# A change to a kernel

A Trainium2 kernel in raw Bass. Each change is traced through the code before it is run; then its result is given, and at the end why.

## The inputs

From the reference program:

~~~python
kernel_name = 'mk_recurrent_d1_jaxref_r4_831326'
_drawn_inputs = setup_inputs
def setup_inputs(seed: int=0):
    np.random.seed(seed)
    _w = jnp.asarray
    def _L0_attn_setup():
        import jax, jax.numpy as jnp
        import numpy as np
        from math import sqrt
        EMBED_DIM = 256
        NUM_HEADS = 16
        HEAD_DIM = EMBED_DIM // NUM_HEADS
        CAUSAL = True
        key = jax.random.key(seed)
        ks = jax.random.split(key, 5)
        B, S, E = (2, 512, EMBED_DIM)
        x = jax.random.normal(ks[0], (B, S, E), dtype=jnp.float32)
        scale = 1.0 / sqrt(E)
        Wq = jax.random.normal(ks[1], (E, E), dtype=jnp.float32) * scale
        Wk = jax.random.normal(ks[2], (E, E), dtype=jnp.float32) * scale
        Wv = jax.random.normal(ks[3], (E, E), dtype=jnp.float32) * scale
        Wo = jax.random.normal(ks[4], (E, E), dtype=jnp.float32) * scale
        return {'x': x, 'Wq': Wq, 'Wk': Wk, 'Wv': Wv, 'Wo': Wo}
    _L0_attn_in = _L0_attn_setup()
    def _L0_ffn_setup():
        import jax, jax.numpy as jnp
        import numpy as np
        DIM = 256
        HIDDEN = 768
        SCALE = 1.0 / 127.0
        def _dequant(w_int, dtype):
            return w_int.astype(dtype) * jnp.asarray(SCALE, dtype)
        key = jax.random.key(seed)
        k_x, k_g, k_u, k_d = jax.random.split(key, 4)
        x = jax.random.normal(k_x, (4, 512, DIM), dtype=jnp.float32)
        w_gate = jax.random.randint(k_g, (HIDDEN, DIM), -127, 128, dtype=jnp.int32)
        w_up = jax.random.randint(k_u, (HIDDEN, DIM), -127, 128, dtype=jnp.int32)
        w_down = jax.random.randint(k_d, (DIM, HIDDEN), -127, 128, dtype=jnp.int32)
        return {'x': x, 'w_gate': w_gate, 'w_up': w_up, 'w_down': w_down}
    _L0_ffn_in = _L0_ffn_setup()
    _d = {'L0_attn_x': _L0_attn_in['x'], 'L0_attn_Wq': _L0_attn_in['Wq'], 'L0_attn_Wk': _L0_attn_in['Wk'], 'L0_attn_Wv': _L0_attn_in['Wv'], 'L0_attn_Wo': _L0_attn_in['Wo'], 'L0_ffn_w_gate': _L0_ffn_in['w_gate'], 'L0_ffn_w_up': _L0_ffn_in['w_up'], 'L0_ffn_w_down': _L0_ffn_in['w_down']}
    _x0 = _d['L0_attn_x']
    _d['L0_attn_x'] = jax.random.normal(jax.random.fold_in(jax.random.key(seed), 1), (16, 512, 256), dtype=_x0.dtype)
    del _x0
    return _d
def setup_inputs(seed=0):
    import zlib
    import numpy as np
    out = dict(_drawn_inputs(seed))
    spreads = {}
    factors = {}
    for name, (base, spread) in spreads.items():
        noise = np.random.default_rng([zlib.crc32(name.encode()), seed]).standard_normal(out[name].shape)
        drawn = base * np.exp(spread * noise) if base else spread * noise
        out[name] = jnp.asarray(drawn.astype(out[name].dtype))
    for name, factor in factors.items():
        out[name] = (out[name] * factor).astype(out[name].dtype)
    return out
~~~

## The kernel

This version passes the check below.

~~~python
import concourse.bass as bass
from concourse import mybir
from contextlib import ExitStack
FP32, F32R, BF16, INT32 = mybir.dt.float32, mybir.dt.float32r, mybir.dt.bfloat16, mybir.dt.int32
ACT = mybir.ActivationFunctionType
ALU = mybir.AluOpType
AX = mybir.AxisListType
P = 128
B, S, E = 16, 512, 256
H = 16
D = E // H
F = 768
KT = E // P
FT = F // P
TT = S // P
PAIRS = H // 2
HALF = 2 * P
STACK = 64
MROW = 3
VW = D + 1
SCALE_W = 1.0 / 127.0
SCALE_S = 1.0 / D ** 0.5
EPS = 1e-5
MASKED = -3.0e38
COUNT = dict(
    f_tr=1, f_qk=4, f_v=2, f_gg=FT, f_gu=FT, f_dn=2, f_op=2, f_mt=2, f_sm=22, f_st=20, f_pv=12,
    d_ln=3, d_rs=1, d_rc=2, d_xn=1, d_xh=1, d_xl=1, d_qh=4, d_ql=4, d_v=2, d_t=FT, d_a=FT, d_h=FT,
    d_hh=FT, d_hl=FT, d_t2=2, d_g=2, d_y=2, d_fin=2, d_nmh=2, d_nml=2, d_sm=22, d_ex=20,
    d_mk=20, d_ov=4, d_on=2, d_oh=2, d_ol=2)
MAXIMA = [(i, range(j, j + together)) for first in (0, PAIRS // 2) for i, together in ((0, 4), (1, 2), (2, 1), (3, 1))
          for j in range(first, first + PAIRS // 2, together)]
PIECES = [[(0, 0, 0)], [(1, 0, 0)], [(0, 1, 0), (0, 3, 384)], [(1, 1, 0), (1, 3, 384)], [(0, 2, 0), (1, 2, 256)]]
RELEASED = dict(tr="d_xl", qk="d_ql", v="d_v", gu="d_h", dn="d_g", op="d_y", mt="d_nml", sm="d_sm", st="d_ex")
WIDTH = dict(tr=2, qk=1, v=1, gu=2, dn=1, op=1, mt=1, sm=2, mk=2, st=2)
RING = 7
def table(text):
    units = [u.split() for u in text.split(",")]
    return [(kind, int(ahead), int(k), tuple(range(int(at[0]), int(at[0]) + WIDTH[kind])) if at else ()) for kind, ahead, k, *at in units]
HEAD = table("""
    wt 0 0, wt 0 1, la 0 0, lb 0 0, tr 0 0 5, qk 0 0 2, qk 0 1 6, ls 0 0, ls 0 1, qk 0 2 4, ls 0 2, sm 0 0 0, mk 0 0 0,
    sm 0 1 4, mk 0 1 4, wt 0 2, wt 0 3, wt 0 4, wt 0 5, wt 0 6, fl 0 0, fl 0 1, if 0 0, gu 0 0 0, sm 0 2 2, sm 0 3 0,
    mk 0 2 2, ld 1 0, mk 0 3 0, gu 0 1 5, qk 0 3 3, ls 0 3, v 0 0 2, sm 0 4 0, mk 0 4 0, sm 0 5 5, mk 0 5 5, sm 0 6 0,
    mk 0 6 0, sm 0 7 2, hs 0 0, mk 0 7 2, sm 0 8 2, la 1 0, mk 0 8 2, gu 0 2 0, sm 0 9 5, hs 0 1, hs 0 2, mk 0 9 5,
    sm 0 10 0, mk 0 10 0, lb 1 0, sm 0 11 5, sm 0 12 0, mk 0 11 5, mk 0 12 0, dn 0 0 2, gu 0 3 3, mt 0 0 0, gu 0 4 5, hs 0 3,
    v 0 1 4, sm 0 13 5, sm 0 14 0, mk 0 13 5, mk 0 14 0, gu 0 5 2, hs 0 4, tr 1 0 5, sm 0 15 0, mk 0 15 0, sm 0 16 3, hs 0 5,
    st 0 0 5, mk 0 16 3, qk 1 0 2, st 0 1 0, st 0 2 4, qk 1 1 6, sm 0 17 0, st 0 3 4, sm 0 18 2, ls 1 0, mk 0 17 0,
    mk 0 18 2, ls 1 1, pv 0 0, sm 0 19 4, sm 0 20 0, pv 0 1, st 0 4 2, mk 0 19 4, mk 0 20 0, dn 0 1 6, st 0 5 2, qk 1 2 4,
    st 0 6 0, st 0 7 5, sm 0 21 2, mk 0 21 2, pv 0 2, ls 1 2, sm 1 0 0, mk 1 0 0, sm 1 1 4, st 0 8 2, pv 0 3, mk 1 1 4,
    gu 1 0 0, mt 0 1 6, st 0 9 4, pv 0 4, sm 1 2 2, sm 1 3 0, mk 1 2 2, ld 2 0, mk 1 3 0, gu 1 1 5, qk 1 3 3, ls 1 3,
    v 1 0 2, st 0 10 5, sm 1 4 0, mk 1 4 0, st 0 11 0, st 0 12 2, sm 1 5 5, mk 1 5 5, pv 0 5, od 0 0, sm 1 6 0, mk 1 6 0,
    st 0 13 5, sm 1 7 2, hs 1 0, mk 1 7 2, pv 0 6, st 0 14 0, st 0 15 4, sm 1 8 2, pv 0 7, la 2 0, mk 1 8 2, gu 1 2 0,
    sm 1 9 5, st 0 16 3, hs 1 1, pv 0 8, hs 1 2, mk 1 9 5, sm 1 10 0, st 0 17 3, mk 1 10 0, lb 2 0, pv 0 9, sm 1 11 5,
    sm 1 12 0, st 0 18 3, mk 1 11 5, or 0 0, ob 0 0, mk 1 12 0, zr 0 0, dn 1 0 2, gu 1 3 3, mt 1 0 0, gu 1 4 5, hs 1 3,
    st 0 19 1, v 1 1 4, sm 1 13 5, on 0 0, sm 1 14 0, mk 1 13 5, mk 1 14 0, gu 1 5 2, hs 1 4, tr 2 0 5, pv 0 10, pv 0 11,
    sm 1 15 0, mk 1 15 0, sm 1 16 3, os 0 0, hs 1 5""")
PERIOD = table("""
    st 0 0 5, od -1 1, mk 0 16 3, qk 1 0 2, st 0 1 0, st 0 2 4, qk 1 1 6, sm 0 17 0, st 0 3 4, sm 0 18 2, ls 1 0, mk 0 17 0,
    mk 0 18 2, ls 1 1, or -1 1, pv 0 0, xr -1 0, sm 0 19 4, ob -1 1, sm 0 20 0, pv 0 1, st 0 4 2, mk 0 19 4, mk 0 20 0,
    dn 0 1 6, st 0 5 2, qk 1 2 4, st 0 6 0, st 0 7 5, sm 0 21 2, mk 0 21 2, pv 0 2, on -1 1, ls 1 2, sm 1 0 0, mk 1 0 0,
    sm 1 1 4, st 0 8 2, pv 0 3, mk 1 1 4, gu 1 0 0, mt 0 1 6, os -1 1, st 0 9 4, pv 0 4, sm 1 2 2, sm 1 3 0, mk 1 2 2,
    ld 2 0, mk 1 3 0, gu 1 1 5, qk 1 3 3, ls 1 3, v 1 0 2, st 0 10 5, sm 1 4 0, mk 1 4 0, op -1 0 4, st 0 11 0, st 0 12 2,
    sm 1 5 5, mk 1 5 5, pv 0 5, od 0 0, sm 1 6 0, mk 1 6 0, st 0 13 5, sm 1 7 2, hs 1 0, mk 1 7 2, pv 0 6, st 0 14 0,
    st 0 15 4, sm 1 8 2, pv 0 7, la 2 0, mk 1 8 2, gu 1 2 0, sm 1 9 5, st 0 16 3, hs 1 1, pv 0 8, hs 1 2, mk 1 9 5,
    sm 1 10 0, st 0 17 3, mk 1 10 0, op -1 1 2, lb 2 0, pv 0 9, sm 1 11 5, sm 1 12 0, st 0 18 3, mk 1 11 5, or 0 0, ob 0 0,
    mk 1 12 0, zr 0 0, dn 1 0 2, gu 1 3 3, mt 1 0 0, gu 1 4 5, hs 1 3, st 0 19 1, v 1 1 4, sm 1 13 5, on 0 0, sm 1 14 0,
    mk 1 13 5, mk 1 14 0, gu 1 5 2, hs 1 4, tr 2 0 5, pv 0 10, pv 0 11, sm 1 15 0, mk 1 15 0, sm 1 16 3, os 0 0, hs 1 5""")
TAIL = table("""
    st 0 0 5, od -1 1, mk 0 16 3, st 0 1 0, st 0 2 4, sm 0 17 0, st 0 3 4, sm 0 18 2, mk 0 17 0, mk 0 18 2, or -1 1, pv 0 0,
    xr -1 0, sm 0 19 4, ob -1 1, sm 0 20 0, pv 0 1, st 0 4 2, mk 0 19 4, mk 0 20 0, dn 0 1 6, st 0 5 2, st 0 6 0, st 0 7 5,
    sm 0 21 2, mk 0 21 2, pv 0 2, on -1 1, st 0 8 2, pv 0 3, mt 0 1 6, os -1 1, st 0 9 4, pv 0 4, st 0 10 5, op -1 0 4,
    st 0 11 0, st 0 12 2, pv 0 5, od 0 0, st 0 13 5, pv 0 6, st 0 14 0, st 0 15 4, pv 0 7, st 0 16 3, pv 0 8, st 0 17 3,
    op -1 1 2, pv 0 9, st 0 18 3, or 0 0, ob 0 0, zr 0 0, st 0 19 1, on 0 0, pv 0 10, pv 0 11, os 0 0, od 0 1, or 0 1,
    xr 0 0, ob 0 1, on 0 1, os 0 1, op 0 0 4, op 0 1 2""")
BRANCH = [kind for kind, *_ in HEAD].index("if")
def build(nc, x, wqT, wkT, wvT, woT, wgT, wuT, wdT, out, scratch_o, scratch_r):
    with ExitStack() as ctx:
        def sb(name, shape, dt=FP32):
            return ctx.enter_context(nc.sbuf_tensor(name, shape, dt))
        def sem(name):
            return ctx.enter_context(nc.semaphore(name))
        W = {w: [sb(f"w{w}_{part}", [P, k, n]) for part in ("hi", "lo")]
             for w, k, n in (("k", KT, E), ("q", KT, E), ("v", KT, E), ("g", KT, F), ("u", KT, F), ("d", FT, E), ("o", KT, E))}
        XR = sb("x_again", [P, TT, E])
        XIN = sb("x_in", [P, TT, E])
        STATS = sb("stats", [P, TT, 6])
        MV = sb("mv", [P, TT, 2])
        VAR = sb("var", [P, TT])
        RSTD = sb("rstd", [P, TT])
        MINUS_HALF = sb("minus_half", [P, TT])
        XT = [sb(f"xt_{part}", [P, KT, S]) for part in ("hi", "lo")]
        QKP = [sb(f"qk_{part}", [P, 4, S]) for part in ("hi", "lo")]
        QS = [sb(f"q_stack{i}", [P, PAIRS, S]) for i in range(2)]
        KS = [sb(f"k_stack{i}", [P, PAIRS, S]) for i in range(2)]
        V = [sb(f"v{i}", [P, TT, H, VW]) for i in range(2)]
        MX = sb("row_max", [P, 2, P])
        NM = [sb(f"neg_max_{part}", [64, P]) for part in ("hi", "lo")]
        PR = sb("probs", [P, 4, 2, 512])
        O = sb("o", [P, 2, S])
        OC = sb("o_compact", [P, S])
        SUMS = sb("sums", [64, 64])
        RSUMS = sb("sum_reciprocals", [64, 64])
        RDEN = sb("o_reciprocals", [P, S])
        OT = [sb(f"o_{part}", [P, KT, S]) for part in ("hi", "lo")]
        T = sb("tanh", [P, 2, 2 * HALF])
        HF = sb("h", [P, 2, 2 * HALF])
        HT = [sb(f"h_{part}", [P, FT, HALF]) for part in ("hi", "lo")]
        GATES = sb("gates", [P, 2, TT, E])
        LOW = sb("low_parts", [P, 4])
        LOW1 = sb("low_parts_all", [1, 1])
        FLAG = sb("low_parts_used", [1, 1], INT32)
        IDF = sb("identity", [P, P])
        IDB = sb("identity_bf16", [P, P], BF16)
        MASK = sb("causal_mask", [P, 4, P], BF16)
        ZERO = sb("zeros", [P, 512], BF16)
        PS = ctx.enter_context(nc.psum_tensor("bank", [P, RING, 512], FP32))
        PVB = ctx.enter_context(nc.psum_tensor("values", [P, 512], FP32))
        sems = {name: sem(name) for name in COUNT}
        s_flag = sem("s_flag")
        s_const, s_fixed = sem("s_const"), sem("s_fixed")
        s_w = {w: sem(f"s_w{w}") for w in W}
        c_wf, c_wh, c_wl = sem("c_wf"), sem("c_wh"), sem("c_wl")
        s_xr, s_sum, s_rst = sem("s_xr"), sem("s_sum"), sem("s_rst")
        s_x, s_out, s_zero, s_rows = sem("s_x"), sem("s_out"), sem("s_zero"), sem("s_rows")
        s_m = [sem(f"s_m{i}") for i in range(2)]
        s_stack = [sem(f"s_stack{i}") for i in range(4)]
        s_ost = [sem(f"s_ost{i}") for i in range(2)]
        s_oc = [sem(f"s_oc{i}") for i in range(2)]
        def r(ap):
            return ap.bitcast(F32R)
        def both(banks):
            return PS[:, banks[0]:banks[0] + 2, :]
        def nth(name, beta, k):
            return beta * COUNT[name] + k + 1
        def wait(e, s, value):
            if value > 0:
                e.wait_ge(s, value)
        def after(e, name, beta, k):
            wait(e, sems[name], nth(name, beta, k))
        def signal(ins, name):
            ins.then_inc(sems[name], 1)
        def parts_product(dst, lhs, rhs, start, stop, parts=((0, 0), (0, 1), (1, 0))):
            for j, (a, b) in enumerate(parts):
                last = nc.tensor.matmul(dst, r(lhs[a]), r(rhs[b]), start=start and j == 0,
                                        stop=stop and j == len(parts) - 1)
            return last
        def weights_split(e, beta, w):
            if beta == 0:
                wait(e, c_wl, ORDER.index(w) + 1)
        short = [False]
        def u_ld(en, e, beta, par, k, banks, prev):
            if en == "sp":
                after(e, "f_tr", beta - 1, 0)
                e.dma_start(XIN[:], x[beta].rearrange("(t p) e -> p t e", p=P)).then_inc(s_x, 16)
        def u_xr(en, e, beta, par, k, banks, prev):
            if en == "sp":
                wait(e, s_out, 32 * beta)
                e.dma_start(XR[:], x[beta].rearrange("(t p) e -> p t e", p=P)).then_inc(s_xr, 16)
        def u_la(en, e, beta, par, k, banks, prev):
            if en == "dve":
                wait(e, s_x, 16 * (beta + 1))
                for t in range(TT):
                    last = e.bn_stats(STATS[:, t, :], XIN[:, t, :])
                signal(last, "d_ln")
                after(e, "d_ln", beta, 0)
                for t in range(TT):
                    last = e.bn_aggr(MV[:, t, :], STATS[:, t, :])
                signal(last, "d_ln")
                after(e, "d_ln", beta, 1)
                signal(e.tensor_scalar_add(VAR[:], MV[:, :, 1], EPS), "d_ln")
            elif en == "pool":
                after(e, "d_ln", beta, 2)
                signal(e.tensor_tensor(RSTD[:], VAR[:], MINUS_HALF[:], ALU.pow), "d_rs")
        def u_lb(en, e, beta, par, k, banks, prev):
            if en == "dve":
                after(e, "d_rs", beta, 0)
                for t in range(TT):
                    last = e.tensor_scalar(XIN[:, t, :], XIN[:, t, :], MV[:, t, 0:1], RSTD[:, t:t + 1],
                                           ALU.subtract, ALU.mult)
                signal(last, "d_xn")
        def u_tr(en, e, beta, par, k, banks, prev):
            if en == "pe":
                after(e, "d_xn", beta, 0)
                prev(e)
                for kt in range(KT):
                    for t in range(TT):
                        last = e.transpose(PS[:, banks[kt], t * P:(t + 1) * P], XIN[:, t, kt * P:(kt + 1) * P], IDF[:])
                signal(last, "f_tr")
            elif en == "act":
                after(e, "f_tr", beta, 0)
                signal(e.activation(r(XT[0][:]), both(banks), ACT.Copy), "d_xh")
            elif en == "dve":
                after(e, "d_xh", beta, 0)
                signal(e.tensor_tensor(r(XT[1][:]), both(banks), XT[0][:], ALU.subtract), "d_xl")
        def u_qk(en, e, beta, par, k, banks, prev):
            w, m = "kqkq"[k], k // 2
            if en == "pe":
                after(e, "d_xl", beta, 0)
                weights_split(e, beta, w)
                prev(e)
                for t in range(KT):
                    last = parts_product(PS[:, banks[0], :], [part[:, t, m * P:(m + 1) * P] for part in W[w]],
                                         [part[:, t, :] for part in XT], t == 0, t == KT - 1)
                signal(last, "f_qk")
            elif en == "act":
                after(e, "f_qk", beta, k)
                wait(e, s_stack[k], 48 * beta)
                signal(e.activation(r(QKP[0][:, k, :]), PS[:, banks[0], :], ACT.Copy), "d_qh")
            elif en == "dve":
                after(e, "d_qh", beta, k)
                signal(e.tensor_tensor(r(QKP[1][:, k, :]), PS[:, banks[0], :], QKP[0][:, k, :], ALU.subtract), "d_ql")
        def u_ls(en, e, beta, par, k, banks, prev):
            if en == "sp":
                m = k // 2
                after(e, "d_ql", beta, k)
                half = slice(m * PAIRS // 2, (m + 1) * PAIRS // 2)
                stack, order = ((KS[par], (0, 0, 1)), (QS[par], (0, 1, 0)))[k % 2]
                for n, part in enumerate(order):
                    e.dma_start(stack[n:P:4, half, :], QKP[part][:, k, :]).then_inc(s_stack[k], 16)
        def u_v(en, e, beta, par, k, banks, prev):
            if en == "pe":
                weights_split(e, beta, "v")
                prev(e)
                for j in range(2):
                    t = 2 * k + j
                    for kt in range(KT):
                        last = parts_product(PS[:, banks[0], j * E:(j + 1) * E], [part[:, kt, t * P:(t + 1) * P] for part in XT],
                                             [part[:, kt, :] for part in W["v"]], kt == 0, kt == KT - 1)
                signal(last, "f_v")
            elif en == "act":
                after(e, "f_v", beta, k)
                if beta < 2:
                    e.wait_ge(s_const, 11)
                signal(e.activation(V[par][:, 2 * k:2 * k + 2, :, 0:D].rearrange("p t h d -> p (t h) d"),
                                    PS[:, banks[0], :].rearrange("p (h d) -> p h d", d=D), ACT.Copy), "d_v")
        def u_gu(en, e, beta, par, k, banks, prev):
            half, pair = divmod(k, FT // 2)
            if en == "pe":
                weights_split(e, beta, "u")
                prev(e)
                for w, n in zip("gu", banks):
                    for i in range(2):
                        f = 2 * pair + i
                        for kt in range(KT):
                            last = parts_product(PS[:, n, i * HALF:(i + 1) * HALF],
                                                 [part[:, kt, f * P:(f + 1) * P] for part in W[w]],
                                                 [part[:, kt, half * HALF:(half + 1) * HALF] for part in XT],
                                                 kt == 0, kt == KT - 1, ((0, 0), (0, 1), (1, 0))[:2 if short[0] else 3])
                    signal(last, "f_gg" if w == "g" else "f_gu")
            elif en == "act":
                after(e, "f_gg", beta, k)
                after(e, "d_h", beta, k - 2)
                signal(e.activation(T[:, k % 2, :], PS[:, banks[0], :], ACT.Tanh, scale=0.5 * SCALE_W), "d_t")
            elif en == "dve":
                slot = k % 2
                after(e, "d_t", beta, k)
                signal(e.scalar_tensor_tensor(out=T[:, slot, :], in0=T[:, slot, :], scalar=1.0, in1=PS[:, banks[0], :],
                                              op0=ALU.add, op1=ALU.mult), "d_a")
                after(e, "f_gu", beta, k)
                after(e, "d_a", beta, k)
                after(e, "d_hl", beta, k - 2)
                signal(e.scalar_tensor_tensor(out=HF[:, slot, :], in0=PS[:, banks[1], :], scalar=0.5 * SCALE_W * SCALE_W,
                                              in1=T[:, slot, :], op0=ALU.mult, op1=ALU.mult), "d_h")
        def u_hs(en, e, beta, par, k, banks, prev):
            f, slot = 2 * (k % (FT // 2)), k % 2
            if en == "act":
                if k == FT // 2:
                    after(e, "f_dn", beta, 0)
                after(e, "d_h", beta, k)
                signal(e.activation(r(HT[0][:, f:f + 2, :]).rearrange("p f s -> p (f s)"), HF[:, slot, :], ACT.Copy), "d_hh")
            elif en == "pool":
                after(e, "d_hh", beta, k)
                signal(e.tensor_tensor(r(HT[1][:, f:f + 2, :]).rearrange("p f s -> p (f s)"), HF[:, slot, :],
                                       HT[0][:, f:f + 2, :].rearrange("p f s -> p (f s)"), ALU.subtract), "d_hl")
        def gate(par, k):
            return GATES[:, par, 2 * k:2 * k + 2, :].rearrange("p t e -> p (t e)")
        def u_dn(en, e, beta, par, k, banks, prev):
            if en == "pe":
                after(e, "d_hl", beta, FT // 2 * (k + 1) - 1)
                weights_split(e, beta, "d")
                prev(e)
                for j in range(2):
                    for f in range(FT):
                        last = parts_product(PS[:, banks[0], j * E:(j + 1) * E], [part[:, f, j * P:(j + 1) * P] for part in HT],
                                             [part[:, f, :] for part in W["d"]], f == 0, f == FT - 1,
                                             ((0, 0), (1, 0), (0, 1))[:2 if short[0] else 3])
                signal(last, "f_dn")
            elif en == "act":
                after(e, "f_dn", beta, k)
                after(e, "d_fin", beta - 2, k)
                signal(e.activation(gate(par, k), PS[:, banks[0], :], ACT.Tanh, scale=0.5 * SCALE_W), "d_t2")
            elif en == "dve":
                after(e, "d_t2", beta, k)
                signal(e.scalar_tensor_tensor(out=gate(par, k), in0=gate(par, k), scalar=1.0, in1=PS[:, banks[0], :],
                                              op0=ALU.add, op1=ALU.mult), "d_g")
        def u_sm(en, e, beta, par, k, banks, prev):
            i, pairs = MAXIMA[k]
            keys, half = P * (i + 1), k // (len(MAXIMA) // 2)
            if en == "pe":
                if k % (len(MAXIMA) // 2) == 0:
                    for which in range(2):
                        wait(e, s_stack[2 * half + which], 48 * (beta + 1))
                    if half == 0 and beta < 2:
                        e.wait_ge(s_rows, 64)
                    elif half == 0:
                        wait(e, s_zero, 16 * (beta - 1))
                prev(e)
                for j, pair in enumerate(pairs):
                    for parity, n in enumerate(banks):
                        low = 64 * parity
                        nc.tensor.matmul(PS[:, n, j * keys:(j + 1) * keys],
                                         r(QS[par][low:low + STACK, pair, i * P:(i + 1) * P]),
                                         r(KS[par][low:low + STACK, pair, 0:keys]), start=j == 0, stop=False,
                                         skip_group_check=True)
        def u_mk(en, e, beta, par, k, banks, prev):
            i, pairs = MAXIMA[k]
            keys, n, half = P * (i + 1), len(pairs), k // (len(MAXIMA) // 2)
            if en == "pe":
                for m in banks:
                    scores = PS[:, m, 0:n * keys].rearrange("p (n t) -> p n t", n=n)
                    last = nc.tensor.matmul(scores[:, :, i * P:keys], IDB[:], MASK[:, 0:n, :], start=False, stop=True,
                                            skip_group_check=True)
                signal(last, "f_sm")
            elif en == "dve":
                after(e, "f_sm", beta, k)
                if beta == 0:
                    e.wait_ge(s_const, 12)
                at = pairs[0] % (PAIRS // 2)
                rows = MX[:, half, 32 * half:32 * half + 32].rearrange("p (b n i) -> p b n i", b=2, i=TT)[:, :, at:at + n, i]
                scores = PS[:, banks[0]:banks[0] + 2, 0:n * keys].rearrange("p b (n t) -> p b n t", n=n)
                signal(e.tensor_reduce(rows, scores, axis=AX.X, op=ALU.max), "d_sm")
        def u_mt(en, e, beta, par, k, banks, prev):
            half = slice(32 * k, 32 * k + 32)
            if en == "pe":
                prev(e, ("sm", len(MAXIMA) // 2 * (k + 1) - 1))
                signal(e.transpose(PS[:, banks[0], 0:P], MX[:, k, :], IDF[:]), "f_mt")
            elif en == "act":
                after(e, "f_mt", beta, k)
                wait(e, s_m[k], 32 * beta)
                signal(e.activation(r(NM[0][half, :]), PS[half, banks[0], 0:P], ACT.Copy, scale=-1.0), "d_nmh")
            elif en == "dve":
                after(e, "d_nmh", beta, k)
                signal(e.scalar_tensor_tensor(out=r(NM[1][half, :]), in0=PS[half, banks[0], 0:P], scalar=-1.0, in1=NM[0][half, :],
                                              op0=ALU.mult, op1=ALU.subtract), "d_nml")
            elif en == "sp":
                after(e, "d_nml", beta, k)
                for part in range(2):
                    e.dma_start(QS[par][MROW + 32 * part:P:64, 4 * k:4 * k + 4, :].rearrange("o a (i s) -> o (a i) s", i=TT),
                                NM[part][half, :]).then_inc(s_m[k], 16)
        def u_zr(en, e, beta, par, k, banks, prev):
            if en == "sp":
                after(e, "f_st", beta, 19)
                e.dma_start(QS[par][MROW:P:32, :, :].rearrange("p a (i s) -> p (a i) s", i=2),
                            ZERO[0:4, :].bitcast(FP32).rearrange("p (o s) -> p o s", o=1).to_broadcast([4, 2 * PAIRS, 256]))\
                 .then_inc(s_zero, 16)
        def u_st(en, e, beta, par, k, banks, prev):
            g, kind = divmod(k, len(PIECES))
            if en == "pe":
                if k % 10 == 0:
                    wait(e, s_m[k // 10], 32 * (beta + 1))
                prev(e)
                for cp, j, at in PIECES[kind]:
                    for parity, n in enumerate(banks):
                        low, pair, w = 64 * parity, 2 * g + cp, S - j * P
                        last = nc.tensor.matmul(PS[:, n, at:at + w], r(KS[par][low:low + STACK, pair, j * P:(j + 1) * P]),
                                                r(QS[par][low:low + STACK, pair, j * P:S]), start=True, stop=True)
                signal(last, "f_st")
            elif en == "act":
                before, kind_before = divmod(k - 4, len(PIECES))
                after(e, "f_pv", beta, 3 * before + kind_before // 2)
                after(e, "f_st", beta, k)
                signal(e.activation(PR[:, k % 4, :, :], both(banks), ACT.Exp, scale=SCALE_S), "d_ex")
            elif en == "pool":
                after(e, "d_ex", beta, k)
                for starts in (((0, 2, 512),), ((0, 2, 512),), ((0, 2, 512), (384, 2, 512)),
                               ((0, 2, 512), (384, 2, 512)), ((0, 4, 256),))[kind]:
                    at, many, apart = starts
                    diag = PR[:, k % 4, :, :].rearrange("p b s -> p (b s)").rearrange("p (m s) -> p m s", s=apart)[:, :, at:at + P]
                    last = e.affine_select(out=diag, in_=diag, compare_op=ALU.is_ge, fill=0.0, base=0,
                                           pattern=[[0, many], [1, P]], channel_multiplier=-1)
                signal(last, "d_mk")
        def u_pv(en, e, beta, par, k, banks, prev):
            g, part = divmod(k, 3)
            if en == "pe":
                if k == 0:
                    after(e, "d_v", beta, 1)
                if part == 0:
                    after(e, "d_ov", beta, g - 1)
                after(e, "d_mk", beta, 5 * g + (1, 3, 4)[part])
                for n in range((1, 2, 1)[part]):
                    for cp in range(2):
                        kind = (cp, 2 + cp, 4)[part]
                        j, at = ((0, 0), ((1, 0), (3, 384))[n], (2, 256 * cp))[part]
                        for parity in range(2):
                            c = 2 * cp + parity
                            last = nc.tensor.matmul(PVB[32 * c:32 * c + VW, j * P:S], V[par][:, j, 4 * g + c, :],
                                                    PR[:, (5 * g + kind) % 4, parity, at:at + S - j * P], start=part == 0, stop=part == 2)
                signal(last, "f_pv")
            elif en == "act" and part == 2:
                wait(e, s_ost[g % 2], 32 * beta + 16 * (g // 2))
                after(e, "f_pv", beta, k)
                signal(e.activation(O[:, g % 2, :], PVB[:], ACT.Copy), "d_ov")
            elif en == "sp" and part == 2:
                wait(e, s_oc[g // 2], 32 * beta)
                after(e, "d_ov", beta, g)
                e.dma_start(scratch_o[g * P:(g + 1) * P, :], O[:, g % 2, :]).then_inc(s_ost[g % 2], 16)
        def heads8(k):
            return scratch_o[k * 2 * P:(k + 1) * 2 * P, :].rearrange("(h r) s -> h r s", r=32)
        def u_od(en, e, beta, par, k, banks, prev):
            if en == "sp":
                for m in range(2):
                    wait(e, s_ost[m], 32 * beta + 16 * (k + 1))
                after(e, "d_ol", beta, k - 1)
                e.dma_start(SUMS[:], heads8(k)[:, D, :].rearrange("h (a s) -> h a s", s=64)).then_inc(s_sum, 16)
                e.dma_start(OC[:], heads8(k)[:, 0:D, :]).then_inc(s_oc[k], 16)
        def u_or(en, e, beta, par, k, banks, prev):
            if en == "dve":
                wait(e, s_sum, 32 * beta + 16 * (k + 1))
                signal(e.reciprocal(RSUMS[:], SUMS[:]), "d_rc")
            elif en == "sp":
                after(e, "d_rc", beta, k)
                e.dma_start(scratch_r[k].rearrange("h (a s) -> (h a) s", s=64), RSUMS[:]).then_inc(s_rst, 16)
        def u_ob(en, e, beta, par, k, banks, prev):
            if en == "sp":
                wait(e, s_rst, 32 * beta + 16 * (k + 1))
                if beta == 0:
                    e.wait_ge(s_rows, 64)
                e.dma_start(RDEN[:], scratch_r[k].rearrange("h (o s) -> h o s", o=1).to_broadcast([8, D, S])).then_inc(s_oc[k], 16)
        def u_on(en, e, beta, par, k, banks, prev):
            if en == "pool":
                wait(e, s_oc[k], 32 * (beta + 1))
                signal(e.tensor_tensor(OC[:], OC[:], RDEN[:], ALU.mult), "d_on")
        def u_os(en, e, beta, par, k, banks, prev):
            if en == "act":
                after(e, "d_on", beta, k)
                signal(e.activation(r(OT[0][:, k, :]), OC[:], ACT.Copy), "d_oh")
            elif en == "dve":
                after(e, "d_oh", beta, k)
                signal(e.tensor_tensor(r(OT[1][:, k, :]), OC[:], OT[0][:, k, :], ALU.subtract), "d_ol")
        def u_op(en, e, beta, par, k, banks, prev):
            if en == "pe":
                after(e, "d_ol", beta, 1)
                prev(e)
                for j in range(2):
                    t = 2 * k + j
                    for kt in range(KT):
                        last = parts_product(PS[:, banks[0], j * E:(j + 1) * E], [part[:, kt, t * P:(t + 1) * P] for part in OT],
                                             [part[:, kt, :] for part in W["o"]], kt == 0, kt == KT - 1)
                signal(last, "f_op")
            elif en == "dve":
                after(e, "f_op", beta, k)
                signal(e.scalar_tensor_tensor(out=gate(par, k), in0=PS[:, banks[0], :], scalar=0.5 * SCALE_W,
                                              in1=gate(par, k), op0=ALU.mult, op1=ALU.mult), "d_y")
            elif en == "pool":
                after(e, "d_y", beta, k)
                if k == 0:
                    wait(e, s_xr, 16 * (beta + 1))
                rows = XR[:, 2 * k:2 * k + 2, :].rearrange("p t e -> p (t e)")
                signal(e.tensor_tensor(rows, gate(par, k), rows, ALU.add), "d_fin")
            elif en == "sp":
                after(e, "d_fin", beta, k)
                e.dma_start(out[beta].rearrange("(t p) e -> p t e", p=P)[:, 2 * k:2 * k + 2, :],
                            XR[:, 2 * k:2 * k + 2, :]).then_inc(s_out, 16)
        def u_wt(en, e, beta, par, k, banks, prev):
            w, src, stage = WEIGHTS[k]
            if en == "act":
                if src.dtype == FP32:
                    e.wait_ge(s_w[w], 16)
                else:
                    e.wait_ge(c_wf, "gud".index(w) + 1)
                e.activation(r(W[w][0][:]).rearrange("p t n -> p (t n)"), stage, ACT.Copy).then_inc(c_wh, 1)
            elif en == "dve":
                if src.dtype == FP32:
                    e.wait_ge(s_w[w], 16)
                e.wait_ge(c_wh, k + 1)
                e.tensor_tensor(r(W[w][1][:]).rearrange("p t n -> p (t n)"), stage,
                                W[w][0][:].rearrange("p t n -> p (t n)"), ALU.subtract).then_inc(c_wl, 1)
            elif en == "pool" and src.dtype != FP32:
                e.wait_ge(s_w[w], 16)
                e.tensor_copy(stage, stage.bitcast(INT32)).then_inc(c_wf, 1)
        def u_if(en, e, beta, par, k, banks, prev):
            pass
        def u_fl(en, e, beta, par, k, banks, prev):
            if en == "dve" and k == 0:
                e.wait_ge(c_wl, len(W))
                for i, w in enumerate("gud"):
                    e.tensor_reduce(LOW[:, i:i + 1], W[w][1][:].rearrange("p t n -> p (t n)"), axis=AX.X, op=ALU.max,
                                    apply_absolute_value=True).then_inc(s_flag, 1)
                e.wait_ge(s_flag, 3)
                e.tensor_reduce(LOW[:, 3:4], LOW[:, 0:3], axis=AX.X, op=ALU.max).then_inc(s_flag, 1)
            elif en == "dve":
                e.wait_ge(s_flag, 5)
                e.tensor_reduce(LOW1[:], PVB[0:1, 0:P], axis=AX.X, op=ALU.max).then_inc(s_flag, 1)
                e.wait_ge(s_flag, 6)
                e.tensor_scalar(FLAG[:], LOW1[:], 0.0, None, ALU.is_gt).then_inc(s_flag, 1)
            elif en == "pe" and k == 1:
                e.wait_ge(s_flag, 4)
                e.transpose(PVB[0:1, 0:P], LOW[:, 3:4], IDF[:]).then_inc(s_flag, 1)
        UNIT = dict(wt=u_wt, ld=u_ld, xr=u_xr, la=u_la, lb=u_lb, tr=u_tr, qk=u_qk, ls=u_ls, v=u_v, gu=u_gu, hs=u_hs,
                    fl=u_fl, dn=u_dn, sm=u_sm, mk=u_mk, mt=u_mt, zr=u_zr, st=u_st, pv=u_pv, od=u_od, ob=u_ob, on=u_on, os=u_os, op=u_op)
        UNIT["or"], UNIT["if"] = u_or, u_if
        def step(en, e, b, units, users):
            for kind, ahead, k, banks in units:
                def prev(e, *also, banks=banks, beta=b + ahead):
                    latest = {u[0]: u for u in sorted([users[n] for n in banks if n in users] + [(kind, beta, k) for kind, k in also])}
                    for last, last_beta, last_k in latest.values():
                        after(e, RELEASED[last], last_beta, last_k)
                UNIT[kind](en, e, b + ahead, (b + ahead) % 2, k, banks, prev)
                if kind in RELEASED:
                    users.update((n, (kind, b + ahead, k)) for n in banks)
        stage_p = PR[:].rearrange("p a b c -> p (a b c)")
        stage_g = GATES[:].rearrange("p a t e -> p (a t e)")
        WEIGHTS = [
            ("k", wkT, stage_p[:, 0:512]), ("q", wqT, stage_p[:, 512:1024]), ("g", wgT, stage_p[:, 1024:2560]),
            ("u", wuT, stage_p[:, 2560:4096]), ("v", wvT, stage_g[:, 1536:2048]), ("o", woT, OC[:]), ("d", wdT, stage_g[:, 0:1536])]
        ORDER = [w for w, *_ in WEIGHTS]
        def later_steps(en, e, users):
            step(en, e, 0, HEAD[BRANCH + 1:], users)
            for b in range(1, B - 1):
                step(en, e, b, [u for u in PERIOD if b + u[1] < B], users)
            step(en, e, B - 1, TAIL, users)
        def run(en, e):
            users = {}
            step(en, e, 0, HEAD[:BRANCH], users)
            if en != "pe":
                later_steps(en, e, users)
                return
            e.wait_ge(s_flag, 7)
            large = e.value_load(FLAG[0:1, 0:1], min_val=0, max_val=1)
            with e.If(large):
                short[0] = False
                later_steps(en, e, dict(users))
            with e.Else():
                short[0] = True
                later_steps(en, e, dict(users))
        block = ctx.enter_context(nc.Block())
        @block.gpsimd
        def _(e):
            e.memset(IDF[:], 0.0).then_inc(s_const, 1)
            e.memset(IDB[:], 0.0).then_inc(s_const, 1)
            e.memset(MASK[:], 0.0).then_inc(s_const, 1)
            e.memset(ZERO[:], 0.0).then_inc(s_const, 1)
            e.memset(MINUS_HALF[:], -0.5).then_inc(s_const, 1)
            e.wait_ge(s_const, 5)
            for m in (IDF, IDB):
                e.affine_select(out=m[:], in_=m[:], compare_op=ALU.not_equal, fill=1.0, base=0,
                                pattern=[[-1, P]], channel_multiplier=1).then_inc(s_const, 1)
            e.affine_select(out=MASK[:], in_=MASK[:], compare_op=ALU.is_ge, fill=MASKED, base=0,
                            pattern=[[0, 4], [-1, P]], channel_multiplier=1).then_inc(s_const, 1)
            e.memset(RDEN[:], 1.0).then_inc(s_const, 1)
            for v in V:
                e.memset(v[:], 1.0).then_inc(s_const, 1)
            e.memset(MX[:], 0.0).then_inc(s_const, 1)
            run("pool", e)
        @block.sync
        def _(e):
            u_ld("sp", e, 0, 0, 0, (), None)
            for w, src, stage in WEIGHTS:
                dst = stage if src.dtype == FP32 else stage.bitcast(INT32)
                e.dma_start(dst.rearrange("p (t n) -> p t n", t=src.shape[0] // P),
                            src.rearrange("(t p) n -> p t n", p=P)).then_inc(s_w[w], 16)
            e.wait_ge(s_const, 9)
            for i in range(2):
                e.dma_start(KS[i][MROW:P:4, :, :], RDEN[0:32, :].rearrange("p (o s) -> p o s", o=1).to_broadcast([32, PAIRS, S]))\
                 .then_inc(s_rows, 16)
                e.dma_start(QS[i][MROW:P:4, :, :].rearrange("p a (i s) -> p (a i) s", i=2),
                            ZERO[0:32, :].bitcast(FP32).rearrange("p (o s) -> p o s", o=1).to_broadcast([32, 2 * PAIRS, 256]))\
                 .then_inc(s_rows, 16)
            run("sp", e)
            e.wait_ge(s_out, 32 * B)
            e.wait_ge(s_zero, 16 * B)
        @block.scalar
        def _(e):
            run("act", e)
        @block.vector
        def _(e):
            run("dve", e)
        @block.tensor
        def _(e):
            e.wait_ge(s_const, 8)
            nc.tensor.matmul(PVB[:], ZERO[:, 0:P], ZERO[:], start=True, stop=True).then_inc(s_fixed, 1)
            run("pe", e)
_IN = [("x", "L0_attn_x"), ("wqT", "L0_attn_Wq"), ("wkT", "L0_attn_Wk"), ("wvT", "L0_attn_Wv"), ("woT", "L0_attn_Wo"),
       ("wgT", "L0_ffn_w_gate"), ("wuT", "L0_ffn_w_up"), ("wdT", "L0_ffn_w_down")]
def kernel(**inputs):
    import numpy as np
    import concourse.bacc as bacc
    from concourse.bass_utils import run_bass_kernel_spmd
    nc = bacc.Bacc("TRN2", target_bir_lowering=False, num_devices=1, dynamic_dma_scratch_size=1024)
    arrays, args = {}, []
    for name, source in _IN:
        a = np.asarray(inputs[source])
        a = a if name == "x" else a.T
        if name in ("wqT", "wkT"):
            a = a.reshape(E, 2, PAIRS // 2, 2, D).transpose(0, 1, 3, 4, 2).reshape(E, E)
        a = np.ascontiguousarray(a)
        arrays[name] = a
        args.append(nc.dram_tensor(name, a.shape, mybir.dt.from_np(a.dtype), kind="ExternalInput").ap())
    out = nc.dram_tensor("out", [B, S, E], FP32, kind="ExternalOutput").ap()
    scratch_o = nc.dram_tensor("scratch_o", [H * 32, S], FP32).ap()
    scratch_r = nc.dram_tensor("scratch_r", [KT, 8, S], FP32).ap()
    build(nc, *args, out, scratch_o, scratch_r)
    r = run_bass_kernel_spmd(nc, [arrays], core_ids=[0])
    return r.results[0]["out"]
~~~

## The check

Each version is built for the chip and then run in the instruction-level simulator with its race detector on. The run must end, and the outputs must be finite and agree with the reference within bounds. A version can fail by a data race, a semaphore race, a deadlock, NaN or inf, wrong values, a read of memory that it has not written, or a refusal by the build. The simulator fills memory that was never written with NaN and refuses most reads of bytes that still belong to an earlier tile.

## Change 1, to the kernel above

~~~diff
--- before.py
+++ after.py
@@ -65,12 +65,22 @@
     mk 1 12 0, zr 0 0, dn 1 0 2, gu 1 3 3, mt 1 0 0, gu 1 4 5, hs 1 3, st 0 19 1, v 1 1 4, sm 1 13 5, on 0 0, sm 1 14 0,
     mk 1 13 5, mk 1 14 0, gu 1 5 2, hs 1 4, tr 2 0 5, pv 0 10, pv 0 11, sm 1 15 0, mk 1 15 0, sm 1 16 3, os 0 0, hs 1 5""")
 TAIL = table("""
-    st 0 0 5, od -1 1, mk 0 16 3, st 0 1 0, st 0 2 4, sm 0 17 0, st 0 3 4, sm 0 18 2, mk 0 17 0, mk 0 18 2, or -1 1, pv 0 0,
-    xr -1 0, sm 0 19 4, ob -1 1, sm 0 20 0, pv 0 1, st 0 4 2, mk 0 19 4, mk 0 20 0, dn 0 1 6, st 0 5 2, st 0 6 0, st 0 7 5,
-    sm 0 21 2, mk 0 21 2, pv 0 2, on -1 1, st 0 8 2, pv 0 3, mt 0 1 6, os -1 1, st 0 9 4, pv 0 4, st 0 10 5, op -1 0 4,
-    st 0 11 0, st 0 12 2, pv 0 5, od 0 0, st 0 13 5, pv 0 6, st 0 14 0, st 0 15 4, pv 0 7, st 0 16 3, pv 0 8, st 0 17 3,
-    op -1 1 2, pv 0 9, st 0 18 3, or 0 0, ob 0 0, zr 0 0, st 0 19 1, on 0 0, pv 0 10, pv 0 11, os 0 0, od 0 1, or 0 1,
-    xr 0 0, ob 0 1, on 0 1, os 0 1, op 0 0 4, op 0 1 2""")
+    st 0 0 5, od -1 1, mk 0 16 3, qk 1 0 2, st 0 1 0, st 0 2 4, qk 1 1 6, sm 0 17 0, st 0 3 4, sm 0 18 2, ls 1 0, mk 0 17 0,
+    mk 0 18 2, ls 1 1, or -1 1, pv 0 0, xr -1 0, sm 0 19 4, ob -1 1, sm 0 20 0, pv 0 1, st 0 4 2, mk 0 19 4, mk 0 20 0,
+    dn 0 1 6, st 0 5 2, qk 1 2 4, st 0 6 0, st 0 7 5, sm 0 21 2, mk 0 21 2, pv 0 2, on -1 1, ls 1 2, sm 1 0 0, mk 1 0 0,
+    sm 1 1 4, st 0 8 2, pv 0 3, mk 1 1 4, gu 1 0 0, mt 0 1 6, os -1 1, st 0 9 4, pv 0 4, sm 1 2 2, sm 1 3 0, mk 1 2 2,
+    mk 1 3 0, gu 1 1 5, qk 1 3 3, ls 1 3, v 1 0 2, st 0 10 5, sm 1 4 0, mk 1 4 0, op -1 0 4, st 0 11 0, st 0 12 2, sm 1 5 5,
+    mk 1 5 5, pv 0 5, od 0 0, sm 1 6 0, mk 1 6 0, st 0 13 5, sm 1 7 2, hs 1 0, mk 1 7 2, pv 0 6, st 0 14 0, st 0 15 4,
+    sm 1 8 2, pv 0 7, mk 1 8 2, gu 1 2 0, sm 1 9 5, st 0 16 3, hs 1 1, pv 0 8, hs 1 2, mk 1 9 5, sm 1 10 0, st 0 17 3,
+    mk 1 10 0, op -1 1 2, pv 0 9, sm 1 11 5, sm 1 12 0, st 0 18 3, mk 1 11 5, or 0 0, ob 0 0, mk 1 12 0, zr 0 0, dn 1 0 2,
+    gu 1 3 3, mt 1 0 0, gu 1 4 5, hs 1 3, st 0 19 1, v 1 1 4, sm 1 13 5, on 0 0, sm 1 14 0, mk 1 13 5, mk 1 14 0, gu 1 5 2,
+    hs 1 4, pv 0 10, pv 0 11, sm 1 15 0, mk 1 15 0, sm 1 16 3, os 0 0, hs 1 5, st 1 0 5, od 0 1, mk 1 16 3, st 1 1 0,
+    st 1 2 4, sm 1 17 0, st 1 3 4, sm 1 18 2, mk 1 17 0, mk 1 18 2, or 0 1, pv 1 0, xr 0 0, sm 1 19 4, ob 0 1, sm 1 20 0,
+    pv 1 1, st 1 4 2, mk 1 19 4, mk 1 20 0, dn 1 1 6, st 1 5 2, st 1 6 0, st 1 7 5, sm 1 21 2, mk 1 21 2, pv 1 2, on 0 1,
+    st 1 8 2, pv 1 3, mt 1 1 6, os 0 1, st 1 9 4, pv 1 4, st 1 10 5, op 0 0 4, st 1 11 0, st 1 12 2, pv 1 5, od 1 0,
+    st 1 13 5, pv 1 6, st 1 14 0, st 1 15 4, pv 1 7, st 1 16 3, pv 1 8, st 1 17 3, op 0 1 2, pv 1 9, st 1 18 3, or 1 0,
+    ob 1 0, zr 1 0, st 1 19 1, on 1 0, pv 1 10, pv 1 11, os 1 0, od 1 1, or 1 1, xr 1 0, ob 1 1, on 1 1, os 1 1, op 1 0 4,
+    op 1 1 2""")
 BRANCH = [kind for kind, *_ in HEAD].index("if")
 def build(nc, x, wqT, wkT, wvT, woT, wgT, wuT, wdT, out, scratch_o, scratch_r):
     with ExitStack() as ctx:
@@ -109,7 +119,7 @@
         LOW1 = sb("low_parts_all", [1, 1])
         FLAG = sb("low_parts_used", [1, 1], INT32)
         IDF = sb("identity", [P, P])
-        IDB = sb("identity_bf16", [P, P], BF16)
+        IDB = sb("half_identities_bf16", [P, 192], BF16)
         MASK = sb("causal_mask", [P, 4, P], BF16)
         ZERO = sb("zeros", [P, 512], BF16)
         PS = ctx.enter_context(nc.psum_tensor("bank", [P, RING, 512], FP32))
@@ -229,7 +239,7 @@
             elif en == "act":
                 after(e, "f_v", beta, k)
                 if beta < 2:
-                    e.wait_ge(s_const, 11)
+                    e.wait_ge(s_const, 13)
                 signal(e.activation(V[par][:, 2 * k:2 * k + 2, :, 0:D].rearrange("p t h d -> p (t h) d"),
                                     PS[:, banks[0], :].rearrange("p (h d) -> p h d", d=D), ACT.Copy), "d_v")
         def u_gu(en, e, beta, par, k, banks, prev):
@@ -315,15 +325,19 @@
             i, pairs = MAXIMA[k]
             keys, n, half = P * (i + 1), len(pairs), k // (len(MAXIMA) // 2)
             if en == "pe":
-                for m in banks:
-                    scores = PS[:, m, 0:n * keys].rearrange("p (n t) -> p n t", n=n)
-                    last = nc.tensor.matmul(scores[:, :, i * P:keys], IDB[:], MASK[:, 0:n, :], start=False, stop=True,
-                                            skip_group_check=True)
+                for upper in range(2):
+                    for parity, m in enumerate(banks):
+                        low = 64 * parity
+                        scores = PS[:, m, 0:n * keys].rearrange("p (n t) -> p n t", n=n)
+                        last = nc.tensor.matmul(scores[:, :, i * P + 64 * upper:keys],
+                                                IDB[low:low + 64, 64 - 64 * upper:192 - 64 * upper],
+                                                MASK[low:low + 64, 0:n, 0:P - 64 * upper], start=False, stop=upper == 1,
+                                                skip_group_check=True)
                 signal(last, "f_sm")
             elif en == "dve":
                 after(e, "f_sm", beta, k)
                 if beta == 0:
-                    e.wait_ge(s_const, 12)
+                    e.wait_ge(s_const, 14)
                 at = pairs[0] % (PAIRS // 2)
                 rows = MX[:, half, 32 * half:32 * half + 32].rearrange("p (b n i) -> p b n i", b=2, i=TT)[:, :, at:at + n, i]
                 scores = PS[:, banks[0]:banks[0] + 2, 0:n * keys].rearrange("p b (n t) -> p b n t", n=n)
@@ -515,9 +529,9 @@
         ORDER = [w for w, *_ in WEIGHTS]
         def later_steps(en, e, users):
             step(en, e, 0, HEAD[BRANCH + 1:], users)
-            for b in range(1, B - 1):
-                step(en, e, b, [u for u in PERIOD if b + u[1] < B], users)
-            step(en, e, B - 1, TAIL, users)
+            for b in range(1, B - 2):
+                step(en, e, b, PERIOD, users)
+            step(en, e, B - 2, TAIL, users)
         def run(en, e):
             users = {}
             step(en, e, 0, HEAD[:BRANCH], users)
@@ -541,11 +555,13 @@
             e.memset(ZERO[:], 0.0).then_inc(s_const, 1)
             e.memset(MINUS_HALF[:], -0.5).then_inc(s_const, 1)
             e.wait_ge(s_const, 5)
-            for m in (IDF, IDB):
-                e.affine_select(out=m[:], in_=m[:], compare_op=ALU.not_equal, fill=1.0, base=0,
-                                pattern=[[-1, P]], channel_multiplier=1).then_inc(s_const, 1)
-            e.affine_select(out=MASK[:], in_=MASK[:], compare_op=ALU.is_ge, fill=MASKED, base=0,
-                            pattern=[[0, 4], [-1, P]], channel_multiplier=1).then_inc(s_const, 1)
+            e.affine_select(out=IDF[:], in_=IDF[:], compare_op=ALU.not_equal, fill=1.0, base=0,
+                            pattern=[[-1, P]], channel_multiplier=1).then_inc(s_const, 1)
+            for low in (0, 64):
+                e.affine_select(out=IDB[low:low + 64, :], in_=IDB[low:low + 64, :], compare_op=ALU.not_equal, fill=1.0, base=64,
+                                pattern=[[-1, 192]], channel_multiplier=1).then_inc(s_const, 1)
+                e.affine_select(out=MASK[low:low + 64, :, :], in_=MASK[low:low + 64, :, :], compare_op=ALU.is_ge, fill=MASKED, base=0,
+                                pattern=[[0, 4], [-1, P]], channel_multiplier=1).then_inc(s_const, 1)
             e.memset(RDEN[:], 1.0).then_inc(s_const, 1)
             for v in V:
                 e.memset(v[:], 1.0).then_inc(s_const, 1)
@@ -558,7 +574,7 @@
                 dst = stage if src.dtype == FP32 else stage.bitcast(INT32)
                 e.dma_start(dst.rearrange("p (t n) -> p t n", t=src.shape[0] // P),
                             src.rearrange("(t p) n -> p t n", p=P)).then_inc(s_w[w], 16)
-            e.wait_ge(s_const, 9)
+            e.wait_ge(s_const, 11)
             for i in range(2):
                 e.dma_start(KS[i][MROW:P:4, :, :], RDEN[0:32, :].rearrange("p (o s) -> p o s", o=1).to_broadcast([32, PAIRS, S]))\
                  .then_inc(s_rows, 16)
@@ -576,7 +592,7 @@
             run("dve", e)
         @block.tensor
         def _(e):
-            e.wait_ge(s_const, 8)
+            e.wait_ge(s_const, 10)
             nc.tensor.matmul(PVB[:], ZERO[:, 0:P], ZERO[:], start=True, stop=True).then_inc(s_fixed, 1)
             run("pe", e)
 _IN = [("x", "L0_attn_x"), ("wqT", "L0_attn_Wq"), ("wkT", "L0_attn_Wk"), ("wvT", "L0_attn_Wv"), ("woT", "L0_attn_Wo"),
~~~

### Trace

1. The hunks, in order.
- `TAIL`: a longer table of units. It touches PSUM ring banks 0 to 6 and every counted semaphore.
- `IDB`: bf16 `[P, P]` becomes `[P, 192]`.
- `u_v` on ACT: `s_const` wait 11 becomes 13.
- `u_mk`: four K=64 matmuls on `IDB` and `MASK` slices replace two K=128 ones. The DVE `s_const` wait 12 becomes 14.
- `later_steps`: unfiltered `PERIOD` for b = 1..13, then `TAIL` at b = 14.
- Pool preamble: `IDB` and `MASK` are built per 64-partition half, giving five `affine_select` in place of three.
- SP `s_const` wait 9 becomes 11.
- PE `s_const` wait 8 becomes 10.

2. Does the schedule lose, repeat or move a unit?
- The old order was `PERIOD` for b = 1..14, filtered by `b + u[1] < B`, then the old tail at b = 15.
- For b = 1 to 13, b + 2 is at most 15, so the filter removed nothing. At b = 14 it removed `ld 2 0`, `la 2 0`, `lb 2 0` and `tr 2 0 5`.
- The new `range(1, B - 2)` ends at 13, where `ld 2 0` reads `x[15]`, the last batch.
- The new `TAIL`, from `st 0 0 5` to `hs 1 5`, compared entry by entry with `PERIOD`, has the same order and banks. It lacks exactly those four units, at the joins `mk 1 2 2, mk 1 3 0`; `pv 0 7, mk 1 8 2`; `op -1 1 2, pv 0 9`; `hs 1 4, pv 0 10`.
- The rest, from `st 1 0 5` to `op 1 1 2`, is the old tail with each offset raised by one: `od -1 1` becomes `od 0 1`, `xr 0 0` becomes `xr 1 0`, `zr 0 0` becomes `zr 1 0`. With b = 14 these give the same beta, 14 or 15.
- `step` uses only `b + ahead`, so units, waits and `users` are unchanged. `s_out` ends at 16·2·16 = 512 = `32 * B` and `s_zero` at 256 = `16 * B`.

3. Do the `s_const` waits still name their producers?
- The five memsets give 1..5. Then `IDF` 6, `IDB[0:64]` 7, `MASK[0:64]` 8, `IDB[64:128]` 9, `MASK[64:128]` 10, `RDEN` 11, `V[0]` 12, `V[1]` 13, `MX` 14.
- PE waits for 10, which covers `IDF`, `IDB`, `MASK` and `ZERO`. SP waits for 11 before copying `RDEN`. ACT waits for 13 before writing `V`. DVE waits for 14 before writing `MX`.
- Can a later increment fill an earlier count? The Trainium skill, GPSIMD Engine Reference, states that a Pool instruction completes when all eight cores are done, and that each core starts N+1 after its share of N. The counts therefore rise in program order.
- The same text warns that consecutive Pool instructions are no barrier between cores. Each select reads only what a memset wrote, and `e.wait_ge(s_const, 5)` stands between them. The two halves touch disjoint partitions.
- `e.memset(IDB[:], 0.0)` covers all 192 columns, so no unwritten byte is read.

4. Is the mask the same? Take p as counted from the slice start, 0..63.
- The `IDB` expression is 64 + p − j, filled with 1.0 where it is zero, so `IDB[low+p, 64+p] = 1`.
- `MASK[low+p, ·, t]` is 0 where p − t ≥ 0 and `MASKED` otherwise.
- upper = 0: the stationary is `IDB[low:low+64, 64:192]`, 64×128, with a one at m = p. Rows 0..63 receive `MASK[m, t]` over 128 columns, and rows 64..127 receive 0·`MASKED`, a zero.
- upper = 1: the stationary is columns 0:128, with a one at m = 64 + p. The destination starts at `i * P + 64` and the moving operand is `MASK[..., 0:64]`. Row 64 + p, column 64 + t is masked where t > p. Rows 0..63 receive zero.
- Together these form the causal triangle, and each element gets `MASKED` at most once. The value −3.0e38 is finite in bf16 and the sum cannot reach −inf.
- Whether the channel index restarts at partition 64, the Trainium skill does not say. If it were absolute, the ones for low = 64 would sit at j = 128..191. Rows 64..127 would be masked correctly by upper = 0, and rows 0..63 of odd heads would stay unmasked.
- In that case only `MX` changes, to a larger maximum. `u_st` masks the probabilities with its own `affine_select`, and the shift cancels in the division by `SUMS`. Scaled scores have unit spread, so `Exp` does not underflow. Both readings give correct output.

5. Shapes and accumulation, trip by trip.
- k = 0: i = 0, n = 4, keys = 128. The destinations are `[128,4,128]` and `[128,4,64]`, against moving `[64,4,128]` and `[64,4,64]`. That is at most 512 columns, one bank.
- k = 1: i = 1, n = 2, keys = 256, with columns 128:256 and 192:256 per pair.
- k = 21: i = 3, n = 1, keys = 512, with columns 384:512 and 448:512.
- Both operands start at partition `low`, 0 or 64, both are bf16 in SBUF, and the output starts at PSUM partition 0.
- `u_sm` clears the bank with `start=j == 0` and then writes every column up to `n * keys`, which sets the bits. All four new matmuls have `start=False` and add.
- `stop=upper == 1` marks the last write per bank. The Trainium skill, PSUM — Partial Sum Buffer, states that this flag has no observable effect.

6. Do two row tiles now write one bank at once?
- That text lists different row tiles in one bank as a collision.
- In `u_sm`, parity 0 (rows 0..63) writes `banks[0]` and parity 1 (rows 64..127) writes `banks[1]`. In `u_mk`, `low = 64 * parity` pairs with `m` in the same way, so each bank has one row tile.
- A bank changes row tile between units: `sm 1 1 4` uses bank 5 with rows 64..127, and `gu 1 1 5` and later `sm 1 5 5` reuse it. Each of these units calls `prev(e)`, and so does `st 0 9 4`, the first to reuse bank 5 after `sm 1 1 4`: `RELEASED["sm"] = "d_sm"` holds it, and PE's later units behind it, until DVE has reduced the bank, which follows `f_sm`.
- The neighbours of `mk 0 16 3` (3, 4) use other banks: `st 0 0 5` (5, 6) precedes it, and `qk 1 0 2` follows on bank 2.
- `signal(last, "f_sm")` still fires once per unit, 22 per batch, on upper 1, parity 1. The Trainium skill, TensorE: Matmul & The Clock Gate, states that matmuls end in program order, so the DVE read of both banks is covered.

7. Does SBUF still hold? Bytes per partition:
- W 53248, XR and XIN 8192, statistics 176, XT 8192, QKP 16384, QS and KS 65536: 151728.
- V 8704, MX 1024, NM 1024, PR 16384, O 4096, OC 2048, SUMS and RSUMS 512, RDEN 2048, OT 8192: 195760.
- T and HF 8192, HT 12288, GATES 8192, LOW, LOW1 and FLAG 24: 224456.
- IDF 512, IDB 384, MASK 1024, ZERO 1024: 227400.
- With `dynamic_dma_scratch_size=1024` the total is 228424, against 224 KiB = 229376, which leaves 952 bytes.
- Padding the small tensors to 64 bytes would add 376, leaving 576. The allocator's exact padding is not printed.

8. Weighing. No fault was followed to a failure. The schedule expands to the same units, the constant waits moved with the count, and the mask is correct. The riskiest new access is the row-tiled mask matmul adding into the score banks. It is closed by `low = 64 * parity`, which matches `u_sm`, and by `prev(e)` waiting on `d_sm` before reuse. The smaller risk is the thin SBUF margin. The forecast is that this version passes.

Verdict before the run: it passes the check (chance of passing: 88 in 100).

### Result

The version failed with a data race.

~~~text
RaceCondition: Serialization hazard (Pool instruction with Q7 core 4 reading SBUF partitions 64-79 then Pool instruction with Q7 core 0 reading SBUF partitions 64-79): the earlier instruction is Pool instruction #11 and engine Pool is only synchronized with Pool instructions through #9 when the current instruction issues; two Q7 cores both reading, or both writing, the same 16 SBUF partitions at the same time can corrupt data and hang the Pool engine (seen on trn2 hardware). Make the Pool engine wait for the earlier instruction's completion before it issues the current one.
Earlier instruction:
I-58 :  PL TensorScalarAffineSelect out=[dt.float32@identity_set:[[128, 128], [1, 128]]] in=[R[Pool_val_1065353216_59], dt.float32@identity_set:[[128, 128], [1, 128]]] base=0 pattern=[[-1, 128]] channel_multiplier=1 compare_op=AluOpType.not_equal fill_value=nan  update:S[s_const]++1
Current instruction:
I-67 :  PL TensorScalarAffineSelect out=[dt.bfloat16@half_identities_bf16_set+12288:[[192, 64], [1, 192]]] in=[R[Pool_val_1065353216_68], dt.bfloat16@half_identities_bf16_set+12288:[[192, 64], [1, 192]]] base=64 pattern=[[-1, 192]] channel_multiplier=1 compare_op=AluOpType.not_equal fill_value=nan  update:S[s_const]++1
~~~

## Trying a fix

The message names two Pool selects: I-58 on all 128 partitions of `IDF`, and I-67 on `IDB[64:128]` (offset 12288 = 64 · 192). Q7 cores are counted from an operand's start partition, so core 4 serves partitions 64-79 in the first and core 0 in the second. `e.wait_ge(s_const, 5)` covers only the memsets, so nothing waits for I-58, Pool instruction #11. The new `low = 64` selects set this off; step 3 compared the two halves, not the full-width neighbours. The same slip follows: `MASK[64:128]` is written by cores 0-3, then `RDEN` is filled at full width, with core 4 on partitions 64-79. A repair that keeps the half-height selects must separate the upper ones from full-width work on both sides. Waits around the loop suffice, since its halves share no partitions.

~~~diff
--- before.py
+++ after.py
@@ -558,4 +558,5 @@
             e.affine_select(out=IDF[:], in_=IDF[:], compare_op=ALU.not_equal, fill=1.0, base=0,
                             pattern=[[-1, P]], channel_multiplier=1).then_inc(s_const, 1)
+            e.wait_ge(s_const, 6)
             for low in (0, 64):
                 e.affine_select(out=IDB[low:low + 64, :], in_=IDB[low:low + 64, :], compare_op=ALU.not_equal, fill=1.0, base=64,
@@ -563,4 +564,5 @@
                 e.affine_select(out=MASK[low:low + 64, :, :], in_=MASK[low:low + 64, :, :], compare_op=ALU.is_ge, fill=MASKED, base=0,
                                 pattern=[[0, 4], [-1, P]], channel_multiplier=1).then_inc(s_const, 1)
+            e.wait_ge(s_const, 10)
             e.memset(RDEN[:], 1.0).then_inc(s_const, 1)
             for v in V:
~~~

`IDF` makes count 6 and the four half selects make 7 to 10, so the two waits finish the full-width select before the loop and the upper selects before `RDEN`. Both waits name increments already issued by Pool, so neither can block, and no other count moves. Later increments come after each wait in Pool order. The remaining risk is a fault hidden behind this one, in the row-tiled mask matmuls or the half-width index; neither was traced to a failure. Chance of passing: 90 in 100.

The patched version passed the check.

The run confirms that the two waits clear the reported hazard and that the row-tiled masks and the half-height selects give accepted values; the patched version was not run on a chip. No run tested `e.wait_ge(s_const, 6)` without `e.wait_ge(s_const, 10)`, so the need for the second wait is read from the code and the rule in the message. The try says that neither wait can block; each does hold Pool until the selects it counts have completed, but neither can hold it for ever. `e.wait_ge(s_const, 6)` gives up the overlap of the `IDF` select with the lower-half selects, which need no such order. With `e.wait_ge(s_const, 10)` kept, a wait for 8 before the `low = 64` pass should mend the reported pair too; no run tested that.

## Why change 1 failed

The deciding rule comes from the message: two Q7 cores must not both read, or both write, the same 16 partitions at once, even in different tensors. In the passing kernel the `IDF` select had only full-height neighbours, so each partition group kept one core. The message reports corruption and hangs seen on trn2; no chip run of this kernel is shown.

The trace in hindsight. Step 3 stopped short: "Each select reads only what a memset wrote, and `e.wait_ge(s_const, 5)` stands between them. The two halves touch disjoint partitions." Both sentences are true, but they do not close the hazard. The step left unasked whether only shared bytes matter and which cores run a slice at 64.

The printed code showed the opening: `IDB[low:low + 64, :]` and `MASK[low:low + 64, :, :]` reach partition 64 as a start with no wait after the `IDF` select, while every Pool compute instruction of the passing kernel starts at partition 0. Step 4 asked whether the channel index restarts at 64, but only for values. Step 8 then ranked the mask matmul as riskiest, and the patched version passed with that matmul unchanged.

The counts in steps 2, 3 and 5 and the sum 227400 in step 7 recount correctly. Step 1 says too much when it lets `TAIL` touch every counted semaphore: with no `ld`, `la`, `lb` or `tr` unit it touches none of `f_tr`, `d_ln`, `d_rs`, `d_xn` and `d_xh`; nothing in the failure turns on that. No second fault showed.

To carry over. When a change gives a Pool compute instruction a new start partition, or drops a wait between two such instructions, check whether an earlier or a later one puts a different Q7 core on the same 16 partitions, both reading or both writing, in any tensor, and whether Pool waits for the first to complete before it issues the second.
